# A change to a kernel

A Trainium2 kernel in raw Bass. Each change is traced through the code before it is run; then its result is given, and at the end why.

## The inputs

From the reference program:

~~~python
kernel_name = 'mk_vit_tower_d1_tok_img4096_r4_0de3b4'
~~~

The reference program's inputs, by name, type and shape:

~~~text
x: float32 [64, 128, 64, 2]
L0_tok_log_dt: float32 [128]
L0_tok_B: float32 [128, 64, 2]
L0_tok_inv_A_real: float32 [128, 64]
L0_tok_A_imag: float32 [128, 64]
L0_attn_wq: float32 [1024, 1024]
L0_attn_wk: float32 [256, 1024]
L0_attn_wv: float32 [256, 1024]
L0_attn_wo: float32 [1024, 1024]
L0_ffn_W_base: float32 [1024, 1024]
L0_ffn_b_base: float32 [1024]
L0_ffn_lora_A: float32 [16, 8, 1024]
L0_ffn_lora_B: float32 [16, 1024, 8]
L0_ffn_router_W: float32 [16, 1024]
L0_ffn_router_b: float32 [16]
L0_ffn_domain_prior: float32 [16]
L0_ffn_active: int32 [4]
~~~

## The kernel

This version passes the check below. Parts that the changes do not touch are left out, as marked.

~~~python
import math
from contextlib import ExitStack
import concourse.bass as bass
import numpy as np
from concourse import mybir
P = 128
ALU = mybir.AluOpType
ACT = mybir.ActivationFunctionType
AX_X = mybir.AxisListType.X
F32 = mybir.dt.float32
F16 = mybir.dt.float16
I32 = mybir.dt.int32
CB, T, NS, D = 64, 128, 64, 1024
L0 = 256
L1 = D // L0
CH = 8
NCH = T // CH
HQ, HKV, HD = 32, 8, 32
GR = HQ // HKV
KC = D // P
NQKV = (HQ + 2 * HKV) * HD
NQ, NO = NQKV // P, D // P
NE, NA, R = 16, 4, 8
AR = NA * R + NA
ROUND = 12582912.0
TURN = 6.2831850
XS = 512.0
LSHIFT = 2.0 ** -20
EPS = 1e-5
NEG = -3e38
SCALING = 2.0
C_ID, C_Q, C_L0, C_MASK, C_COS, C_SIN, C_E = 0, 128, 129, 385, 513, 545, 577
C_DR = C_E + 1
C_OWN = C_DR + R
C_ONE = C_OWN + 1
C_ALL = C_ONE + 1
def constants():
# ... lines 38 to 41 left out
    c[:, C_MASK:C_MASK + T] = np.where(np.arange(T)[None, :] <= np.arange(T)[:, None], 0.0, NEG)
    inv = (1.0 / np.float32(10000.0) ** (np.arange(0, HD, 2, dtype=np.float32) / HD)).astype(np.float32)
    ang = (np.arange(T, dtype=np.float32)[:, None] * inv[None, :]).astype(np.float32)
    cos, sin = np.cos(ang.astype(np.float64)), np.sin(ang.astype(np.float64))
    c[:, C_COS:C_COS + HD] = np.concatenate([cos, cos], 1).astype(np.float32) * LSHIFT
    c[:, C_SIN:C_SIN + HD] = np.concatenate([-sin, sin], 1).astype(np.float32) * LSHIFT
    c[0:NE, C_E] = np.arange(NE)
    c[:, C_DR:C_DR + R] = (np.arange(P)[:, None] % R) == np.arange(R)[None, :]
# ... lines 50 to 52 left out
def token_kernel(nc, sem, x, log_dt, b_re_im, inv_a, a_imag, const, ident, w, tok_h):
    with ExitStack() as ctx:
        def sb(name, shape, dt=F32):
            return ctx.enter_context(nc.sbuf_tensor(name, shape, dt))
        def pb(name, shape, dt=F32):
            return ctx.enter_context(nc.psum_tensor(name, shape, dt))
# ... lines 59 to 69 left out
        th = sb("th", [P, NS])
        wmag = sb("wmag", [P, L1 - 1, NS])
        wre = sb("wre", [P, L1 - 1, NS])
        wim = sb("wim", [P, L1 - 1, NS])
        tmp = sb("tmp", [P, 18, NS])
        gre = sb("gre", [P, L1, NS])
        gim = sb("gim", [P, L1, NS])
        mix = sb("mix", [P, 6, L1 - 1, NS])
        NT = 2 * L1 + 2
        tab_h = sb("tab_h", [P, NT, P])
        tab_c = tab_h[:, :, :].rearrange("p t (n a) -> p a t n", a=2)
        tab = sb("tab", [P, NT, P])
        tabc = sb("tabc", [P, 2, NT, CH])
        xc = sb("xc", [P, 2, CH // 2, NS, 2])
        xs = sb("xs", [P, 2, CH // 2, NS, 2])
        u = sb("u", [P, 2, CH, L0])
        k = sb("k", [P, CH, L0])
        v = sb("v", [P, 2, CH, L0])
        z = sb("z", [P, 2, CH, L1, CB])
        c2 = sb("c2", [P, CH, CB])
        z2 = sb("z2", [P, CH, L1, CB])
        part_max = sb("part_max", [P, 2, NCH])
        kout = ctx.enter_context(nc.sbuf_tensor("kout", [P, 2, 4, 2, L0], F32, side="right"))
        ct1 = pb("ct1", [P, 2, CH, CB])
        ct2 = pb("ct2", [P, 2, CH, CB])
        kps = [pb(f"kps{i}", [P, 2, L0]) for i in range(4)]
        tps = [ct1, ct2]
        s_tabin = sem("tables_loaded")
        s_xin = [sem(f"x_loaded{i}") for i in range(2)]
        s_kst = w["k_stored"]
        s_at = sem("act_table_step")
        s_dt = sem("dve_table_step")
        s_whole = sem("table_whole_turns")
        s_tabh = sem("tables_ready")
        s_tt = sem("tables_turned")
        s_tev = sem("tables_copied")
        s_tabc = sem("chunk_tables")
        s_swap = sem("x_swapped")
        s_ct = sem("c_turned")
        s_u = sem("turns_ready")
        s_k = sem("whole_turns")
        s_f = sem("fraction_ready")
        s_e = sem("decay_ready")
# ... lines 113 to 118 left out
        s_kp = sem("k_in_psum")
        s_part = sem("maxima_of_parts")
        s_kev = sem("k_copied")
        x_v = x.rearrange("c (j e) n r -> e c j (n r)", e=2)
        out_v = tok_h.rearrange("c h (q e l) -> e c h q l", e=2, l=L0)
        def chunks(eng, body):
            body(-1, 1)
            body(0, 0)
            body(1, 1)
            with eng.Fori(1, NCH // 2 - 2) as pair:
                body(pair * 2, 0)
                body(pair * 2 + 1, 1)
            for ch in range(NCH - 4, NCH):
                body(ch, ch % 2)
        def exists(ch):
            return not isinstance(ch, int) or 0 <= ch < NCH
        def by_step(c):
            return c.unsqueeze(2).to_broadcast([P, CH, L1, CB])
        def by_column(row, r):
            return tabc[:, r, row:row + L1].rearrange("p m h -> p h m").unsqueeze(3).to_broadcast([P, CH, L1, CB])
        block = ctx.enter_context(nc.Block())
        @block.sync
        def _(sp):
            sp.dma_start(const[:, :], ident).then_inc(s_tabin, 16)
            sp.dma_start(ldt[:, :], log_dt.rearrange("(h a) -> h a", a=1)).then_inc(s_tabin, 16)
            sp.dma_start(iar[:, :], inv_a).then_inc(s_tabin, 16)
            sp.dma_start(aim[:, :], a_imag).then_inc(s_tabin, 16)
            sp.dma_start(bri[:, :, :], b_re_im).then_inc(s_tabin, 16)
            def load_x(ch, r):
                for e in range(2):
                    sp.dma_start(xc[e * CB:(e + 1) * CB, r],
                                 x_v[e, :, bass.ds(ch * (CH // 2), CH // 2), :]).then_inc(s_xin[r], 16)
            load_x(0, 0)
            load_x(1, 1)
            at = 0
            for name in ("wq", "wk", "wv"):
                n = w[name].shape[0] // P
                sp.dma_start(w["raw_a"][:, at:at + n], w[name].rearrange("(i p) k -> p i k", p=P)).then_inc(w["qkv_in"], 16)
                at += n
            for h in range(HQ):
                at = h // 16 * 512 + h % GR * P + h // GR % 4 * HD
                sp.dma_start(w["raw_b"][:, :, at:at + HD],
                             w["wo"].rearrange("(i p) k -> p i k", p=P)[:, :, h * HD:(h + 1) * HD]).then_inc(w["wo_in"], 16)
            def body(ch, r):
                if not exists(ch):
                    return
                if exists(ch + 2):
                    sp.wait_ge(s_ct, ch + 1)
                    load_x(ch + 2, r)
                for g in range(CH // 4):
                    sp.wait_ge(s_kev, ch * CH + g * 4 + 4)
                    for e in range(2):
                        sp.dma_start(out_v[e, :, bass.ds(ch * CH + g * 4, 4)],
                                     kout[e * CB:(e + 1) * CB, g % 2]).then_inc(s_kst[g % 2], 16)
            chunks(sp, body)
        @block.gpsimd
        def _(pool):
            def swap(ch, r):
                pool.wait_ge(s_xin[r], (ch - r) * 16 + 32)
                if exists(ch - 2):
                    pool.wait_ge(s_ct, ch - 1)
                for a in range(2):
                    ins = nc.gpsimd.tensor_tensor(xs[:, r, :, :, a], xc[:, r, :, :, 1 - a],
                                                  const[:, C_ONE:C_ONE + 1].unsqueeze(1).to_broadcast([P, CH // 2, NS]), ALU.mult)
                ins.then_inc(s_swap, 1)
            def body(ch, r):
                if not exists(ch):
                    pool.wait_ge(s_tabin, 80)
                    swap(0, 0)
                    swap(1, 1)
                if not exists(ch + 1):
                    return
                nxt = 1 - r
                pool.wait_ge(s_c2, ch + 2)
                pool.wait_ge(s_tabc, ch + 2)
                if exists(ch):
                    pool.wait_ge(s_z, ch + 1)
                nc.gpsimd.tensor_tensor(z2[:, :], by_step(c2[:, :, :]), by_column(L1, nxt), ALU.mult).then_inc(s_z2, 1)
                pool.wait_ge(s_z2, ch + 2)
                pool.wait_ge(s_z1, ch + 2)
                nc.gpsimd.tensor_tensor(z[:, nxt], z[:, nxt], z2[:, :], ALU.add).then_inc(s_z, 1)
                if exists(ch) and exists(ch + 2):
                    swap(ch + 2, r)
            chunks(pool, body)
            pool.wait_ge(w["s_mx"], 2)
            nc.gpsimd.partition_all_reduce(w["mxa"][:, 0:2], w["mx"][:, 0:2], P,
                                           bass.bass_isa.ReduceOp.max).then_inc(w["s_all"], 1)
        @block.scalar
        def _(act):
            def step(ins):
                ins.then_inc(s_at, 1)
            act.wait_ge(s_tabin, 80)
            step(nc.scalar.activation(dt[:, :], ldt[:, :], ACT.Exp))
            step(nc.scalar.activation(ear[:, :], iar[:, :], ACT.Exp))
            act.wait_ge(s_dt, 1)
            step(nc.scalar.activation(e0[:, :], re[:, :], ACT.Exp))
            step(nc.scalar.activation(th[:, :], re[:, :], ACT.Tanh, scale=0.5))
            for m in range(1, L1):
                step(nc.scalar.activation(wmag[:, m - 1], re[:, :], ACT.Exp, scale=float(m * L0)))
            act.wait_ge(s_dt, 11)
            step(nc.scalar.activation(sines[:, :, :], turns[:, :, :], ACT.Sin, scale=TURN))
            act.wait_ge(s_tt, 2)
            half = NT // 2
            for i in range(2):
                nc.scalar.activation(tab[:, i * half:(i + 1) * half, :],
                                     tps[i][:, :, :, :].rearrange("p r a b -> p (r a b)")[:, 0:half * P]
                                     .rearrange("p (a b) -> p a b", b=P), ACT.Copy).then_inc(s_tev, 1)
            def body(ch, r):
                def decay(nxt):
                    act.wait_ge(s_tabc, ch + 2)
                    if exists(ch - 1):
                        act.wait_ge(s_kp, ch * CH)
                    for h in range(CH):
                        ins = nc.scalar.activation(v[:, nxt, h], const[:, C_L0:C_L0 + L0], ACT.Exp,
                                                   scale=tabc[:, nxt, NT - 2, h:h + 1])
                    ins.then_inc(s_e, 1)
                def sine(nxt):
                    act.wait_ge(s_f, ch + 2)
                    nc.scalar.activation(u[:, nxt], u[:, nxt], ACT.Sin, scale=TURN).then_inc(s_sin, 1)
                def copies(h0, h1):
                    for h in range(h0, h1):
                        act.wait_ge(s_kp, ch * CH + h + 1)
                        if h % 4 == 0 and (not isinstance(ch, int) or ch >= 1):
                            act.wait_ge(s_kst[h // 4 % 2], ch * 32)
                        nc.scalar.activation(kout[:, h // 4 % 2, h % 4], kps[h % 4][:, :, :], ACT.Copy).then_inc(s_kev, 1)
                parts = (decay, sine) if r else (sine, decay)
                if exists(ch + 1):
                    act.wait_ge(s_ct, ch + 2)
                    if exists(ch):
                        act.wait_ge(s_z2, ch + 1)
                    nc.scalar.activation(c2[:, :, :], ct2[:, 1 - r], ACT.Copy).then_inc(s_c2, 1)
                    parts[0](1 - r)
                if exists(ch):
                    copies(0, 3)
                if exists(ch + 1):
                    parts[1](1 - r)
                if exists(ch):
                    copies(3, CH)
            chunks(act, body)
        @block.vector
        def _(dve):
            n = [0]
            def step(ins):
                n[0] += 1
                ins.then_inc(s_dt, 1)
                dve.wait_ge(s_dt, n[0])
            V = nc.vector
            TS, TT, STT = V.tensor_scalar, V.tensor_tensor, V.scalar_tensor_tensor
# ... lines 267 to 324 left out
            def body(ch, r):
                nxt = 1 - r
                if exists(ch + 1):
                    if exists(ch - 1):
                        dve.wait_ge(s_e, ch)
                        dve.wait_ge(s_z2, ch)
                    V.tensor_copy(tabc[:, nxt], tab[:, :, bass.ds((ch + 1) * CH, CH)]).then_inc(s_tabc, 1)
                    dve.wait_ge(s_tabc, ch + 2)
                    for h in range(CH):
                        ins = TS(u[:, nxt, h], const[:, C_L0:C_L0 + L0], tabc[:, nxt, NT - 1, h:h + 1],
                                 const[:, C_Q:C_Q + 1], ALU.mult, ALU.add)
                    ins.then_inc(s_u, 1)
                    dve.wait_ge(s_u, ch + 2)
                    TS(k[:, :], u[:, nxt], ROUND, -ROUND, ALU.add, ALU.add).then_inc(s_k, 1)
                    dve.wait_ge(s_k, ch + 2)
                    TT(u[:, nxt], u[:, nxt], k[:, :], ALU.subtract).then_inc(s_f, 1)
                if exists(ch):
                    dve.wait_ge(s_e, ch + 1)
                    dve.wait_ge(s_sin, ch + 1)
                    TT(v[:, r], v[:, r], u[:, r], ALU.mult).then_inc(s_v, 1)
                if exists(ch + 1):
                    dve.wait_ge(s_ct, ch + 2)
                    if exists(ch - 1):
                        dve.wait_ge(s_kp, ch * CH)
                    TT(z[:, nxt], by_step(ct1[:, nxt]), by_column(0, nxt), ALU.mult).then_inc(s_z1, 1)
                if exists(ch):
                    for i, (raw, come, all_in) in enumerate(((w["raw_a"], w["qkv_in"], 48), (w["raw_b"], w["wo_in"], 16 * HQ))):
                        if not isinstance(ch, int) or ch < 2:
                            dve.wait_ge(come, all_in)
                        n_part = raw.shape[1] * D // NCH
                        V.tensor_reduce(part_max[:, i, bass.ds(ch, 1)],
                                        raw[:, :, :].rearrange("p i k -> p (i k)")[:, bass.ds(ch * n_part, n_part)],
                                        AX_X, ALU.max, apply_absolute_value=True).then_inc(s_part, 1)
            chunks(dve, body)
            dve.wait_ge(s_part, 2 * NCH)
            for i in range(2):
                V.tensor_reduce(w["mx"][:, i:i + 1], part_max[:, i], AX_X, ALU.max).then_inc(w["s_mx"], 1)
        @block.tensor
        def _(pe):
            idt = const[:, C_ID:C_ID + P]
            pe.wait_ge(s_tabh, 1)
            for i in range(NT):
                half = NT // 2
                ps = tps[i // half][:, :, :, :].rearrange("p r a b -> p (r a b)")
                ins = nc.tensor.transpose(ps[:, i % half * P:(i % half + 1) * P], tab_h[:, i], idt)
                if i % half == half - 1:
                    ins.then_inc(s_tt, 1)
            pe.wait_ge(s_tev, 2)
            def turn_c(ch, r):
                pe.wait_ge(s_swap, ch + 1)
                if exists(ch - 2):
                    pe.wait_ge(s_z1, ch - 1)
                    pe.wait_ge(s_c2, ch - 1)
                for j in range(CH // 2):
                    for src, dst in ((xc, ct1), (xs, ct2)):
                        ins = nc.tensor.transpose(dst[:, r, 2 * j:2 * j + 2].rearrange("p a b -> p (a b)"),
                                                  src[:, r, j], idt)
                ins.then_inc(s_ct, 1)
            def body(ch, r):
                if exists(ch):
                    pe.wait_ge(s_z, ch + 1)
                    pe.wait_ge(s_v, ch + 1)
                    for h in range(CH):
                        if h >= 4 or exists(ch - 1):
                            pe.wait_ge(s_kev, ch * CH + (h - 3))
                        for q in range(2):
                            ins = nc.tensor.matmul(kps[h % 4][:, q], z[:, r, h, 2 * q:2 * q + 2].rearrange("p a b -> p (a b)"),
                                                   v[:, r, h], start=True, stop=True)
                        ins.then_inc(s_kp, 1)
                    if exists(ch + 2):
                        turn_c(ch + 2, r)
                else:
                    turn_c(0, 0)
                    turn_c(1, 1)
            chunks(pe, body)
S_QKV, S_O, S_B, S_AR, S_LB, U_SC, U_O, U_B, U_AR, U_L, P_QKV, P_O, P_B, P_AR, P_LB, N_SCALES = range(16)
def prepare_weights(nc, sem, w, keep):
    with ExitStack() as ctx:
        def sb(name, shape, dt=F32):
            return ctx.enter_context(nc.sbuf_tensor(name, shape, dt))
        def pb(name, shape, dt=F32):
            return ctx.enter_context(nc.psum_tensor(name, shape, dt))
        const, id16, scal, minus_half = keep["const"], keep["id16"], keep["scal"], keep["minus_half"]
        raw_a, raw_b = w["raw_a"], w["raw_b"]
        spare = keep["b_lo"][:, :, :].rearrange("p c n -> p (c n)").bitcast(F32).rearrange("p (i n) -> p i n", i=4)
        la, rw, lbt = spare[:, 0], spare[0:NE, 1], spare[:, 2]
# ... lines 411 to 418 left out
        prs = sb("prs", [P, NA])
        mx, mxa = w["mx"], w["mxa"]
        ring = [pb(f"wt{i}", [P, 4, P]) for i in range(4)]
        ps_ar = pb("ps_ar", [P, KC, AR])
        ps_b = pb("ps_b", [P, 2, 512])
        ps_p = pb("ps_p", [P, 2, NA])
        s_in = [w["qkv_in"], w["wo_in"], sem("w_base_loaded"), sem("lora_b_loaded")]
        s_small = sem("small_weights_loaded")
        s_hot = sem("one_hots_step")
        s_sel = sem("selection_ready")
        s_all = w["s_all"]
        s_lmx = sem("later_maxima_by_partition")
        s_sc = sem("scale_step")
        s_pr = sem("priors_step")
# ... lines 433 to 439 left out
        jobs = []
        for i in range(NQ):
            for a in range(2):
                jobs.append((raw_a, i, a, "qkv"))
        for i in range(NO):
            for a in range(2):
                jobs.append((raw_b, i, a, "o"))
        for i in range(NO):
            for a in range(2):
                jobs.append((raw_a, i, a, "b"))
        TENSOR = {"qkv": 0, "o": 1, "b": 2}
        J_HOT, J_AR, J_LB, J_PICK, J_END = 14, 16, 2 * NQ, 2 * NQ + 6, 2 * NQ + 2 * NO
        block = ctx.enter_context(nc.Block())
        @block.sync
        def _(sp):
            for done in w["k_stored"]:
                sp.wait_ge(done, T // 8 * 32)
            sp.dma_start(la[:, :], w["lora_a"].rearrange("e r k -> (e r) k")).then_inc(s_small, 16)
            sp.dma_start(rw[:, :], w["router_w"]).then_inc(s_small, 16)
            sp.dma_start(acti[:, :], w["active"].rearrange("(o a) -> o a", o=1).to_broadcast([P, NA])).then_inc(s_small, 16)
            sp.dma_start(prb[:, 0:1], w["prior"].rearrange("(e o) -> e o", o=1)).then_inc(s_small, 16)
            sp.dma_start(prb[:, 1:2], w["router_b"].rearrange("(e o) -> e o", o=1)).then_inc(s_small, 16)
            sp.dma_start(keep["bias"][:, :], w["b_base"].rearrange("(o n) -> o n", o=1).to_broadcast([P, D])).then_inc(s_small, 16)
            for c in range(KC):
                sp.dma_start(lb[:, c], w["lora_b"][:, c * P:(c + 1) * P, :].rearrange("e o r -> o e r")).then_inc(s_in[3], 16)
            half = NO // 2
            for i in range(2):
                sp.wait_ge(s_wt, 2 * half * (i + 1))
                sp.dma_start(raw_a[:, i * half:(i + 1) * half],
                             w["wb"][i * half * P:(i + 1) * half * P].rearrange("(i p) k -> p i k", p=P)).then_inc(s_in[2], 16)
        @block.gpsimd
        def _(pool):
            nc.gpsimd.memset(minus_half[:, :], -0.5)
            nc.gpsimd.memset(keep["shift"][:, :], LSHIFT).then_inc(s_cst, 1)
            pool.wait_ge(s_lmx, 1)
            nc.gpsimd.partition_all_reduce(mxa[:, 2:3], mx[:, 2:3], P, bass.bass_isa.ReduceOp.max).then_inc(s_all, 1)
            pool.wait_ge(s_lmx, 3)
            nc.gpsimd.partition_all_reduce(mxa[:, 3:5], mx[:, 3:5], P, bass.bass_isa.ReduceOp.max).then_inc(s_all, 1)
        @block.scalar
        def _(act):
            nc.scalar.activation(id16[:, :], const[:, C_ID:C_ID + P], ACT.Copy).then_inc(s_cst, 1)
            def high(j):
                raw, i, a, name = jobs[j]
                if i == 0 and a == 0:
                    act.wait_ge(s_scal[TENSOR[name]], 1)
                act.wait_ge(s_wt, j + 1)
                nc.scalar.activation(keep[name + "_hi"][:, 4 * a:4 * a + 4, i * P:(i + 1) * P], ring[j % 4][:, :, :],
                                     ACT.Copy, scale=scal[:, S_QKV + TENSOR[name]:S_QKV + TENSOR[name] + 1]).then_inc(s_whi, 1)
            for j in range(J_LB):
                high(j)
            act.wait_ge(s_lbt, 1)
            nc.scalar.activation(lbt[:, :], ps_b[:, :, :].rearrange("p a b -> p (a b)"), ACT.Copy).then_inc(s_lbt, 1)
            for j in range(J_LB, J_END):
                high(j)
            act.wait_ge(s_pr, 1)
            nc.scalar.activation(prs[:, :], prs[:, :], ACT.Ln).then_inc(s_pr, 1)
            act.wait_ge(s_scal[3], 1)
            act.wait_ge(s_ps, 3)
            nc.scalar.activation(keep["lbs"][:, :], ps_b[:, :, :].rearrange("p a b -> p (a b)"), ACT.Copy,
                                 scale=scal[:, S_LB:S_LB + 1]).then_inc(s_lbt, 1)
            nc.scalar.activation(keep["ar_hi"][:, :, :], ps_ar[:, :, :], ACT.Copy,
                                 scale=scal[:, S_AR:S_AR + 1]).then_inc(s_lbt, 1)
            for j in range(J_END, len(jobs)):
                high(j)
        @block.vector
        def _(dve):
            V = nc.vector
            TS, TT, STT = V.tensor_scalar, V.tensor_tensor, V.scalar_tensor_tensor
            n = [0]
            k = [0]
            def scale_step(ins):
                n[0] += 1
                ins.then_inc(s_sc, 1)
                dve.wait_ge(s_sc, n[0])
            def hot_step(ins):
                k[0] += 1
                ins.then_inc(s_hot, 1)
                dve.wait_ge(s_hot, k[0])
            def absmax(col, src):
                V.tensor_reduce(mx[:, col:col + 1], src, mybir.AxisListType.XY, ALU.max,
                                apply_absolute_value=True).then_inc(s_lmx, 1)
            def powers(c0, c1):
                m, p, s = mxa[:, c0:c1], scal[:, P_QKV + c0:P_QKV + c1], scal[:, c0:c1]
                scale_step(TS(m, m, 2.0 ** -20, None, ALU.max))
                scale_step(TS(p.bitcast(I32), m.bitcast(I32), 0x7F800000, None, ALU.bitwise_and))
                scale_step(TS(s.bitcast(I32), p.bitcast(I32), -1.0, float((127 + 14 + 127) << 23), ALU.mult, ALU.add))
            def col(i):
                return scal[:, i:i + 1]
            def low(j):
                raw, i, a, name = jobs[j]
                dve.wait_ge(s_whi, j + 1)
                cut = (slice(None), slice(4 * a, 4 * a + 4), slice(i * P, (i + 1) * P))
                STT(keep[name + "_lo"][cut], ring[j % 4][:, :, :], col(S_QKV + TENSOR[name]), keep[name + "_hi"][cut],
                    ALU.mult, ALU.subtract).then_inc(s_wlo, 1)
            dve.wait_ge(s_all, 1)
            powers(0, 1)
            scale_step(TT(col(U_SC), col(P_QKV), col(P_QKV), ALU.mult))
            TS(col(U_SC), col(U_SC), -1.0 / math.sqrt(HD) / 64.0, None, ALU.mult).then_inc(s_scal[0], 1)
            for j in range(J_HOT):
                low(j)
            dve.wait_ge(s_small, 96)
            hot_step(V.tensor_copy(actf[:, :], acti[:, :]))
            hot_step(TS(hot[:, :], actf[0:NE, :], const[0:NE, C_E:C_E + 1], None, ALU.is_equal))
            hot_step(TS(own[:, :], actf[:, :], const[:, C_OWN:C_OWN + 1], None, ALU.is_equal))
            for i in range(4):
                hot_step(TT(sel[:, i], own[:, :].unsqueeze(2).to_broadcast([P, NA, R]),
                            const[:, C_DR:C_DR + R].unsqueeze(1).to_broadcast([P, NA, R]), ALU.mult))
            for i in range(2):
                ins = TS(prw[:, i], const[0:NE, C_L0:C_L0 + P], 0.0, prb[:, i:i + 1], ALU.mult, ALU.add)
            ins.then_inc(s_sel, 1)
            for j in range(J_HOT, 2 * NQ):
                low(j)
            powers(1, 2)
            STT(col(U_O), col(P_QKV), 2.0 ** -17, col(P_O), ALU.mult, ALU.mult).then_inc(s_scal[1], 1)
            dve.wait_ge(s_ps, 1)
            TS(prs[:, :], ps_p[:, 0], 1e-12, None, ALU.add).then_inc(s_pr, 1)
            for j in range(2 * NQ, J_LB + 2):
                low(j)
            dve.wait_ge(s_in[2], 32)
            absmax(2, raw_a[:, 0:NO, :])
            for j in range(J_LB + 2, J_PICK):
                low(j)
            dve.wait_ge(s_ps, 3)
            absmax(3, ps_ar[:, :, :])
            absmax(4, ps_b[:, :, :])
            for j in range(J_PICK, J_END):
                low(j)
            dve.wait_ge(s_all, 3)
            powers(2, 3)
            TS(col(U_B), col(P_B), 2.0 ** -14 / XS, None, ALU.mult).then_inc(s_scal[2], 1)
            powers(3, 5)
            scale_step(TS(col(U_AR), col(P_AR), 2.0 ** -14 / XS, None, ALU.mult))
            STT(col(U_L), col(P_AR), SCALING * 2.0 ** -17, col(P_LB), ALU.mult, ALU.mult).then_inc(s_scal[3], 1)
            dve.wait_ge(s_pr, 2)
            TT(keep["lp"][:, :], prs[:, :], ps_p[:, 1], ALU.add)
            dve.wait_ge(s_lbt, 4)
            for i in (1, 3):
                rows = slice(32 * i, 32 * i + 32)
                STT(keep["lbs"][rows, :], ps_b[rows].rearrange("p a b -> p (a b)"), scal[rows, S_LB:S_LB + 1],
                    keep["lbs"][rows, :], ALU.mult, ALU.subtract)
            STT(keep["ar_lo"][:, :, :], ps_ar[:, :, :], col(S_AR), keep["ar_hi"][:, :, :], ALU.mult, ALU.subtract)
            for j in range(J_END, len(jobs)):
                low(j)
        @block.tensor
        def _(pe):
            idt = const[:, C_ID:C_ID + P]
            def turn(j):
                raw, i, a, name = jobs[j]
                if i == 0 and a == 0:
                    pe.wait_ge(s_in[TENSOR[name]], {"qkv": 48, "o": 16 * HQ, "b": 32}[name])
                if j >= 4:
                    pe.wait_ge(s_wlo, j - 3)
                for c in range(4):
                    ins = nc.tensor.transpose(ring[j % 4][:, c], raw[:, i, (4 * a + c) * P:(4 * a + c + 1) * P], idt)
                ins.then_inc(s_wt, 1)
            for j in range(J_AR):
                turn(j)
            pe.wait_ge(s_sel, 1)
            for i in range(2):
                ins = nc.tensor.matmul(ps_p[:, i], prw[:, i], hot[:, :], start=True, stop=True)
            ins.then_inc(s_ps, 1)
            for c in range(KC):
                turn(J_AR + c)
                nc.tensor.matmul(ps_ar[:, c, 0:NA * R], la[:, c * P:(c + 1) * P],
                                 sel[:, 0].rearrange("p a r -> p (a r)"), start=True, stop=True)
                ins = nc.tensor.matmul(ps_ar[:, c, NA * R:AR], rw[:, c * P:(c + 1) * P], hot[:, :], start=True, stop=True)
            ins.then_inc(s_ps, 1)
            pe.wait_ge(s_in[3], 16 * KC)
            for c in range(KC):
                ins = nc.tensor.transpose(ps_b[:, c // 4, c % 4 * P:(c % 4 + 1) * P], lb[:, c].rearrange("p e r -> p (e r)"), idt)
            ins.then_inc(s_lbt, 1)
            for j in range(J_LB, J_PICK):
                turn(j)
            pe.wait_ge(s_lbt, 2)
            for i in range(2):
                ins = nc.tensor.matmul(ps_b[:, i], sel[:, :, :, :].rearrange("p i a r -> p (i a r)"),
                                       lbt[:, i * 512:(i + 1) * 512], start=True, stop=True)
            ins.then_inc(s_ps, 1)
            for j in range(J_PICK, len(jobs)):
                turn(j)
def tower(nc, sem, tok_h, keep, out):
    with ExitStack() as ctx:
        def sb(name, shape, dt=F32):
            return ctx.enter_context(nc.sbuf_tensor(name, shape, dt))
        def pb(name, shape, dt=F32):
            return ctx.enter_context(nc.psum_tensor(name, shape, dt))
# ... lines 626 to 633 left out
        xt_lo = sb("xt_lo", [P, KC, P], F16)
        rope_a = sb("rope_a", [P, 2, 16, HD])
        rope_b = sb("rope_b", [P, 2, 16, HD])
        heads = sb("heads", [P, 5, 8, P], F16)
        stack = sb("stack", [P, 5, 8, P], F16)
        v_next = sb("v_next", [P, HKV * HD])
        v_cur = sb("v_cur", [P, HKV * HD])
        marks = sb("marks", [P, 4])
        masked = sb("masked", [P, 2, GR, T])
        negmax = sb("negmax", [P, 2, GR])
        probs = sb("probs", [P, 2, GR, T])
        sums = sb("sums", [P, 2, GR])
        rsum = sb("rsum", [P, 2, GR])
        probs_t = sb("probs_t", [P, 4, GR * T])
        at_hi = sb("at_hi", [P, 2, GR, T], F16)
        at_lo = sb("at_lo", [P, 2, GR, T], F16)
        hres = sb("hres", [P, D])
        r = sb("r", [P, D])
# ... lines 652 to 666 left out
        zt = sb("zt", [P, P], F16)
        score = [pb(f"score{i}", [P, GR, T]) for i in range(2)]
        turned = pb("turned", [P, GR, T])
        pv = pb("pv", [P, GR, T])
        bank_a = [pb(f"bank_a{i}", [P, 512]) for i in range(2)]
        bank_b = [pb(f"bank_b{i}", [P, 512]) for i in range(2)]
# ... lines 673 to 722 left out
        MADE = {"k": 1, 0: 2, 1: 3, 2: 4, 3: 5}
        TURNED = {0: 1, 1: 2, "k": 3, 2: 4, 3: 5}
        def turns(eng, turn):
            for b in range(-2, 3):
                turn(b, b >= 0, b >= -1, True, b >= 1, b >= 2)
            with eng.Fori(3, CB - 2) as b:
                turn(b, True, True, True, True, True)
            for b in range(CB - 2, CB + 2):
                turn(b, b < CB, b < CB - 1, False, b <= CB, True)
        def some(n):
            return not isinstance(n, int) or n > 0
        def await_(eng, s, n):
            if some(n):
                eng.wait_ge(s, n)
        block = ctx.enter_context(nc.Block())
        @block.sync
        def _(sp):
            def turn(b, attention, qkv, norm, rest, finish):
                if norm:
                    await_(sp, s_xn, b + 2)
                    sp.dma_start(hin[:, :], tok_h[bass.ds(b + 2, 1)].rearrange("o t k -> (o t) k")).then_inc(s_hin, 16)
                if finish:
                    sp.wait_ge(s_lev, (b - 1) * 2)
                    sp.dma_start(out[bass.ds(b - 2, 1)].rearrange("o t k -> (o t) k"), r[:, :]).then_inc(s_out, 16)
                if attention:
                    await_(sp, s_wev, b * 2)
                    sp.dma_start(hres[:, :], tok_h[bass.ds(b, 1)].rearrange("o t k -> (o t) k")).then_inc(s_hres, 16)
            turns(sp, turn)
            sp.wait_ge(s_out, CB * 16)
        @block.gpsimd
        def _(pool):
            def turn(b, attention, qkv, norm, rest, finish):
                def normalise(u):
                    pool.wait_ge(s_rec, b * 8 + (u + 1))
                    pool.wait_ge(s_exp, b * 8 + (u + 1))
                    p = probs[:, u % 2]
                    nc.gpsimd.tensor_tensor(p, p, rsum[:, u % 2].unsqueeze(2).to_broadcast([P, GR, T]),
                                            ALU.mult).then_inc(s_norm, 1)
                def rope(j):
                    n, a, hs = b + 1, j % 2, 8 if j == 0 else 16
                    pool.wait_ge(s_rope, n * 3 + (j + 1))
                    nc.gpsimd.tensor_tensor(rope_a[:, a, 0:hs], rope_a[:, a, 0:hs], rope_b[:, a, 0:hs],
                                            ALU.add).then_inc(s_rope2, 1)
                if attention:
                    normalise(0)
                if norm:
                    pool.wait_ge(s_bn1, (b + 2) * 4 + 4)
                    nc.gpsimd.tensor_tensor(rstd1[:, :], var1[:, :], minus_half[:, :], ALU.pow).then_inc(s_rstd1, 1)
                if attention:
                    pool.wait_ge(s_vev, b + 1)
                    await_(pool, s_pv, b * 2)
                    nc.gpsimd.tensor_tensor(v_cur[:, :], v_next[:, :], shift[:, :].to_broadcast([P, HKV * HD]),
                                            ALU.mult).then_inc(s_v, 1)
                    normalise(1)
                    normalise(2)
                if qkv:
                    rope(0)
                if attention:
                    normalise(3)
                if rest:
                    pool.wait_ge(s_bn2, b * 4)
                    nc.gpsimd.tensor_tensor(rstd2[:, :], var2[:, :], minus_half[:, :], ALU.pow).then_inc(s_rstd2, 1)
                if attention:
                    normalise(4)
                if qkv:
                    rope(1)
                if attention:
                    normalise(5)
                if qkv:
                    rope(2)
                if attention:
                    normalise(6)
                if rest:
                    pool.wait_ge(s_yn, b)
                    nc.gpsimd.tensor_tensor(r[:, :], r[:, :], keep["bias"][:, :], ALU.add).then_inc(s_bias, 1)
                if attention:
                    normalise(7)
            turns(pool, turn)
        @block.scalar
        def _(act):
            A = nc.scalar.activation
            def turn(b, attention, qkv, norm, rest, finish):
                n, m, p = b + 1, b + 2, b - 1
                def exps(u):
                    act.wait_ge(s_max, b * 8 + (u + 1))
                    if u >= 2 or some(b):
                        act.wait_ge(s_turn, b * 8 + (u - 1))
                        act.wait_ge(s_rec, b * 8 + (u - 1))
                    for g in range(GR):
                        ins = A(probs[:, u % 2, g], masked[:, u % 2, g], ACT.Exp, bias=negmax[:, u % 2, g:g + 1],
                                scale=-1.0, accum_out=sums[:, u % 2, g:g + 1])
                    ins.then_inc(s_exp, 1)
                def copy_turned(c, u):
                    act.wait_ge(s_turn, c * 8 + (u + 1))
                    if u >= 4 or some(c):
                        act.wait_ge(s_pv, c * 2 + u // 4)
                    A(probs_t[:, u % 4], turned[:, :, :].rearrange("p g t -> p (g t)"), ACT.Copy).then_inc(s_tev, 1)
                def attention_high(c, a):
                    act.wait_ge(s_pv, c * 2 + (a + 1))
                    await_(act, s_w, c * 2)
                    A(at_hi[:, a], pv[:, :, :], ACT.Copy).then_inc(s_ahi, 1)
                def heads_high(c):
                    job = 0 if c == "k" else c // 2 + 1
                    act.wait_ge(s_rope2, n * 3 + (job + 1))
                    if some(n):
                        act.wait_ge(s_st, n * 5 - (5 - TURNED[c]))
                    if c == "k":
                        src = rope_a[:, 0, 0:8].unsqueeze(2).to_broadcast([P, 8, 2, HD])
                        dst = heads[:, 4].rearrange("p h (s w d) -> p h s w d", s=2, w=2)[:, :, :, 0]
                    else:
                        src = rope_a[:, job % 2, c % 2 * 8:c % 2 * 8 + 8].unsqueeze(2).to_broadcast([P, 8, 2, HD])
                        dst = heads[:, c, :, 0:2 * HD].rearrange("p h (s d) -> p h s d", s=2)
                    A(dst, src, ACT.Copy).then_inc(s_hhi, 1)
                def copy_stack(of, c):
                    at = 4 if c == "k" else c
                    act.wait_ge(s_st, of * 5 + TURNED[c])
                    if some(of):
                        act.wait_ge(s_score, of * 8 - (8 - min(2 * at + 2, 8)))
                    A(stack[:, at], bank_a[0 if c == 2 else 1][:, :].bitcast(F16).rearrange("p (h t) -> p h t", t=T),
                      ACT.Copy).then_inc(s_sev, 1)
                def high(dst, bank, i, ready, count, free, used, done):
                    act.wait_ge(ready, count + (i + 1))
                    await_(act, free, used)
                    A(dst[:, 4 * i:4 * i + 4], bank[:, :].rearrange("p (c t) -> p c t", c=4), ACT.Copy).then_inc(done, 1)
                def x_high(i):
                    high(xt_hi, bank_a[0], i, s_xt, m * 2, s_q, m * 2, s_xhi)
                def y_high(i):
                    high(yt_hi, bank_b[i], i, s_yt, p * 2, s_ff, p * 2, s_yhi)
# ... lines 851 to 862 left out
                if qkv:
                    act.wait_ge(s_kv, n + 1)
                    await_(act, s_v, n)
                    A(v_next[:, :], bank_a[0][:, HKV * HD:2 * HKV * HD], ACT.Copy).then_inc(s_vev, 1)
                if attention:
                    exps(2)
# ... lines 869 to 914 left out
        def _(dve):
            V = nc.vector
            TS, TT, STT = V.tensor_scalar, V.tensor_tensor, V.scalar_tensor_tensor
            def col(i):
                return scal[:, i:i + 1]
            def turn(b, attention, qkv, norm, rest, finish):
                n, m, p, f = b + 1, b + 2, b - 1, b - 2
                def maxima(u):
                    dve.wait_ge(s_score, b * 8 + (u + 1))
                    if u >= 2 or some(b):
                        dve.wait_ge(s_exp, b * 8 + (u - 1))
                    V.memset(marks[:, u % 2:u % 2 + 1], 0.0)
                    for g in range(GR):
                        ins = V.tensor_tensor_reduce(masked[:, u % 2, g], score[u % 2][:, g], const[:, C_MASK:C_MASK + T],
                                                     col(U_SC), 3e38, ALU.add, ALU.min, negmax[:, u % 2, g:g + 1])
                    ins.then_inc(s_max, 1)
                def invert(u):
                    dve.wait_ge(s_exp, b * 8 + (u + 1))
                    if u >= 2 or some(b):
                        dve.wait_ge(s_norm, b * 8 + (u - 1))
                    V.reciprocal(rsum[:, u % 2], sums[:, u % 2]).then_inc(s_rec, 1)
                def attention_low(c, a):
                    dve.wait_ge(s_ahi, c * 2 + (a + 1))
                    await_(dve, s_w, c * 2)
                    TT(at_lo[:, a], pv[:, :, :], at_hi[:, a], ALU.subtract).then_inc(s_alo, 1)
# ... lines 940 to 959 left out
                def heads_low(c):
                    dve.wait_ge(s_hhi, n * 5 + MADE[c])
                    if c == "k":
                        at, full = 4, rope_a[:, 0, 0:8]
                        dst = heads[:, 4].rearrange("p h (s w d) -> p h s w d", s=2, w=2)[:, :, :, 1]
                    else:
                        at, full = c, rope_a[:, (c // 2 + 1) % 2, c % 2 * 8:c % 2 * 8 + 8]
                        dst = heads[:, c, :, 2 * HD:4 * HD].rearrange("p h (s d) -> p h s d", s=2)
                    hi = heads[:, at, :, 0:HD].unsqueeze(2).to_broadcast([P, 8, 2, HD])
                    TT(dst, full.unsqueeze(2).to_broadcast([P, 8, 2, HD]), hi, ALU.subtract).then_inc(s_heads, 1)
                def norm_stats(src, stats, mv, var, mark, s_bn, c, last):
                    for i in range(2):
                        if last is not None:
                            last(i)
                        V.bn_stats(stats[:, i], src[:, i * 512:(i + 1) * 512]).then_inc(s_bn, 1)
                    dve.wait_ge(s_bn, c * 4 + 2)
                    V.memset(mark, 0.0)
                    V.bn_aggr(mv[:, :], stats[:, :, :].rearrange("p a b -> p (a b)")).then_inc(s_bn, 1)
                    dve.wait_ge(s_bn, c * 4 + 3)
                    TS(var[:, :], mv[:, 1:2], EPS, 1.0 / (XS * XS), ALU.add, ALU.mult).then_inc(s_bn, 1)
                def low(dst, hi, bank, i, s_hi, count, done):
                    dve.wait_ge(s_hi, count + (i + 1))
                    TT(dst[:, 4 * i:4 * i + 4], bank[:, :].rearrange("p (c t) -> p c t", c=4), hi[:, 4 * i:4 * i + 4],
                       ALU.subtract).then_inc(done, 1)
                def add_wo(i):
                    dve.wait_ge(s_w, p * 2 + (i + 1))
                    if i == 0:
                        dve.wait_ge(s_hres, b * 16)
                        await_(dve, s_out, p * 16)
                    cut = slice(i * 512, (i + 1) * 512)
                    STT(r[:, cut], bank_b[1 - i][:, :], col(U_O), hres[:, cut], ALU.mult, ALU.add).then_inc(s_wev, 1)
                    dve.wait_ge(s_wev, p * 2 + (i + 1))
                def add_out(i, bank, scale, ready, before, count, done):
                    dve.wait_ge(ready, f * 2 + (i + 1))
                    dve.wait_ge(before, count)
                    cut = slice(i * 512, (i + 1) * 512)
                    STT(r[:, cut], bank[:, :], col(scale), r[:, cut], ALU.mult, ALU.add).then_inc(done, 1)
# ... lines 997 to 1061 left out
                if rest:
                    dve.wait_ge(s_ar, b)
                    STT(logit[:, :], bank_b[0][:, NA * R:AR], col(U_AR), keep["lp"][:, :], ALU.mult, ALU.add).then_inc(s_zd, 1)
                    dve.wait_ge(s_zd, p * 4 + 1)
                    V.tensor_reduce(lmax[:, :], logit[:, :], AX_X, ALU.max, negate=True).then_inc(s_lmax, 1)
                if attention:
                    invert(6)
# ... lines 1069 to 1095 left out
        def _(pe):
            MM = nc.tensor.matmul
            idt = const[:, C_ID:C_ID + P]
            def turn(b, attention, qkv, norm, rest, finish):
                n, m, p, f = b + 1, b + 2, b - 1, b - 2
                def scores(u):
                    if u in (0, 4, 6):
                        pe.wait_ge(s_sev, b * 5 + {0: TURNED["k"], 4: TURNED[2], 6: TURNED[3]}[u])
                    if u >= 2 or some(b):
                        pe.wait_ge(s_max, b * 8 + (u - 1))
                    for g in range(GR):
                        h = u * GR + g
                        ins = MM(score[u % 2][:, g], stack[:, h // 8, h % 8], stack[:, 4, u], start=True, stop=True)
                    ins.then_inc(s_score, 1)
                def turn_probs(c, u):
                    pe.wait_ge(s_norm, c * 8 + (u + 1))
                    if u > 0 or some(c):
                        pe.wait_ge(s_tev, c * 8 + u)
                    for g in range(GR):
                        ins = nc.tensor.transpose(turned[:, g], probs[:, u % 2, g], idt)
                    ins.then_inc(s_turn, 1)
# ... lines 1117 to 1129 left out
                def dense(bank, lhs, name, cols, part, done):
                    hi, lo = keep[name + "_hi"], keep[name + "_lo"]
                    for c in range(4 * part, 4 * part + 4):
                        for i, (x, w) in enumerate(((lhs[0], hi), (lhs[0], lo), (lhs[1], hi))):
                            ins = MM(bank, x(c), w[:, c, cols], start=(c == 0 and i == 0), stop=(c == KC - 1 and i == 2))
                    if part == 1:
                        ins.then_inc(done, 1)
                def by_chunk(t):
                    return lambda c: t[:, c]
# ... lines 1139 to 1141 left out
                def kv(part):
                    if part == 0:
                        pe.wait_ge(s_xhi, n * 2 + 2)
                        pe.wait_ge(s_xlo, n * 2 + 2)
                        if some(n):
                            pe.wait_ge(s_sev, b * 5 + TURNED[2])
                    dense(bank_a[0][:, :], xt, "qkv", slice(1024, 1536), part, s_kv)
                def q(j, part):
                    if j == 0 and part == 0:
                        await_(pe, s_sev, n * 5)
                    elif part == 0:
                        pe.wait_ge(s_rope, n * 3 + 1)
                        pe.wait_ge(s_vev, n + 1)
                    dense(bank_a[1 - j][:, :], xt, "qkv", slice(j * 512, (j + 1) * 512), part, s_q)
                def wo(j, part):
                    if j == 0 and part == 0:
                        pe.wait_ge(s_ahi, p * 2 + 2)
                        pe.wait_ge(s_alo, p * 2 + 2)
                    if part == 0 and some(p):
                        pe.wait_ge(s_lev, p * 2 - (1 - j))
                    dense(bank_b[1 - j][:, :], at, "o", slice(j * 512, (j + 1) * 512), part, s_w)
                def turn_heads(of, c, free):
                    pe.wait_ge(s_heads, of * 5 + MADE[c])
                    for s, count in free:
                        pe.wait_ge(s, count)
                    bank = bank_a[0 if c == 2 else 1][:, :].bitcast(F16)
                    for h in range(8):
                        ins = nc.tensor.transpose(bank[:, h * T:(h + 1) * T], heads[:, 4 if c == "k" else c, h], id16[:, :])
                    ins.then_inc(s_st, 1)
                def turn_norm(src, bank, i, done):
                    for c in range(4):
                        ins = nc.tensor.transpose(bank[:, c * T:(c + 1) * T], src[:, (4 * i + c) * P:(4 * i + c + 1) * P], idt)
                    ins.then_inc(done, 1)
                def ffn(j, part):
                    dense(bank_b[1 - j][:, :], yt, "b", slice(j * 512, (j + 1) * 512), part, s_ff)
                def lora(j):
                    pe.wait_ge(s_fev, f * 2 + (j + 1))
                    MM(bank_b[1 - j][:, :], zt[:, :], keep["lbs"][:, j * 512:(j + 1) * 512],
                       start=True, stop=True).then_inc(s_lo, 1)
                if attention:
                    scores(0)
# ... lines 1183 to 1283 left out
def vit_tower_kernel(nc, x, log_dt, b_re_im, inv_a, a_imag, wq, wk, wv, wo, wb, b_base, lora_a, lora_b,
                     router_w, router_b, prior, active, const_in, out):
    tok_h = nc.dram_tensor("tok_h", [CB, T, D], F32).ap()
    with ExitStack() as ctx:
        def sem(name):
            return ctx.enter_context(nc.semaphore(name))
        def sb(name, shape, dt=F32):
            return ctx.enter_context(nc.sbuf_tensor(name, shape, dt))
        const = sb("const", [P, C_ALL])
        raw_scope = ctx.enter_context(ExitStack())
        raw_a = raw_scope.enter_context(nc.sbuf_tensor("raw_a", [P, NQ, D], F32, side="right"))
        raw_b = raw_scope.enter_context(nc.sbuf_tensor("raw_b", [P, NO, D], F32, side="right"))
        weights = {"wq": wq, "wk": wk, "wv": wv, "wo": wo, "wb": wb, "b_base": b_base, "lora_a": lora_a,
                   "lora_b": lora_b, "router_w": router_w, "router_b": router_b, "prior": prior, "active": active,
                   "raw_a": raw_a, "raw_b": raw_b, "qkv_in": sem("qkv_loaded"), "wo_in": sem("wo_loaded"),
                   "k_stored": [sem(f"k_stored{i}") for i in range(2)],
                   "mx": sb("mx", [P, 5]), "mxa": sb("mxa", [P, 5]), "s_mx": sem("maxima_by_partition"),
                   "s_all": sem("maxima")}
# ... lines 1302 to 1311 left out
_INS = ['x', 'L0_tok_log_dt', 'L0_tok_B', 'L0_tok_inv_A_real', 'L0_tok_A_imag', 'L0_attn_wq', 'L0_attn_wk', 'L0_attn_wv',
        'L0_attn_wo', 'L0_ffn_W_base', 'L0_ffn_b_base', 'L0_ffn_lora_A', 'L0_ffn_lora_B', 'L0_ffn_router_W',
        'L0_ffn_router_b', 'L0_ffn_domain_prior', 'L0_ffn_active']
def kernel(**inputs):
# ... lines 1316 to 1321 left out
    for name in _INS:
        a = _np.ascontiguousarray(inputs[name])
        arrays[f"in_{name}_dram"] = a
        args.append(nc.dram_tensor(f"in_{name}_dram", a.shape, _mybir.dt.from_np(a.dtype), kind="ExternalInput").ap())
    arrays["constants_dram"] = constants()
    args.append(nc.dram_tensor("constants_dram", (P, C_ALL), F32, kind="ExternalInput").ap())
    args.append(nc.dram_tensor("out_0_dram", (CB, T, D), F32, kind="ExternalOutput").ap())
# ... lines 1329 to 1332 left out
~~~

## The check

Each version is built for the chip and then run in the instruction-level simulator with its race detector on. The run must end, and the outputs must be finite and agree with the reference within bounds. A version can fail by a data race, a semaphore race, a deadlock, NaN or inf, wrong values, a read of memory that it has not written, or a refusal by the build. The simulator fills memory that was never written with NaN and refuses most reads of bytes that still belong to an earlier tile.

## Change 1, to the kernel above

~~~diff
--- before.py
+++ after.py
@@ -88,7 +88,7 @@
         z = sb("z", [P, 2, CH, L1, CB])
         c2 = sb("c2", [P, CH, CB])
         z2 = sb("z2", [P, CH, L1, CB])
-        part_max = sb("part_max", [P, 2, NCH])
+        part_max = sb("part_max", [P, NCH])
         kout = ctx.enter_context(nc.sbuf_tensor("kout", [P, 2, 4, 2, L0], F32, side="right"))
         ct1 = pb("ct1", [P, 2, CH, CB])
         ct2 = pb("ct2", [P, 2, CH, CB])
@@ -155,10 +155,6 @@
                 n = w[name].shape[0] // P
                 sp.dma_start(w["raw_a"][:, at:at + n], w[name].rearrange("(i p) k -> p i k", p=P)).then_inc(w["qkv_in"], 16)
                 at += n
-            for h in range(HQ):
-                at = h // 16 * 512 + h % GR * P + h // GR % 4 * HD
-                sp.dma_start(w["raw_b"][:, :, at:at + HD],
-                             w["wo"].rearrange("(i p) k -> p i k", p=P)[:, :, h * HD:(h + 1) * HD]).then_inc(w["wo_in"], 16)
             def body(ch, r):
                 if not exists(ch):
                     return
@@ -200,8 +196,8 @@
                 if exists(ch) and exists(ch + 2):
                     swap(ch + 2, r)
             chunks(pool, body)
-            pool.wait_ge(w["s_mx"], 2)
-            nc.gpsimd.partition_all_reduce(w["mxa"][:, 0:2], w["mx"][:, 0:2], P,
+            pool.wait_ge(w["s_mx"], 1)
+            nc.gpsimd.partition_all_reduce(w["mxa"][:, 0:1], w["mx"][:, 0:1], P,
                                            bass.bass_isa.ReduceOp.max).then_inc(w["s_all"], 1)
         @block.scalar
         def _(act):
@@ -217,6 +213,10 @@
                 step(nc.scalar.activation(wmag[:, m - 1], re[:, :], ACT.Exp, scale=float(m * L0)))
             act.wait_ge(s_dt, 11)
             step(nc.scalar.activation(sines[:, :, :], turns[:, :, :], ACT.Sin, scale=TURN))
+            for h in range(HQ):
+                at = h // 16 * 512 + h % GR * P + h // GR % 4 * HD
+                act.dma_start(w["raw_b"][:, :, at:at + HD],
+                             w["wo"].rearrange("(i p) k -> p i k", p=P)[:, :, h * HD:(h + 1) * HD]).then_inc(w["wo_in"], 16)
             act.wait_ge(s_tt, 2)
             half = NT // 2
             for i in range(2):
@@ -348,17 +348,15 @@
                         dve.wait_ge(s_kp, ch * CH)
                     TT(z[:, nxt], by_step(ct1[:, nxt]), by_column(0, nxt), ALU.mult).then_inc(s_z1, 1)
                 if exists(ch):
-                    for i, (raw, come, all_in) in enumerate(((w["raw_a"], w["qkv_in"], 48), (w["raw_b"], w["wo_in"], 16 * HQ))):
-                        if not isinstance(ch, int) or ch < 2:
-                            dve.wait_ge(come, all_in)
-                        n_part = raw.shape[1] * D // NCH
-                        V.tensor_reduce(part_max[:, i, bass.ds(ch, 1)],
-                                        raw[:, :, :].rearrange("p i k -> p (i k)")[:, bass.ds(ch * n_part, n_part)],
-                                        AX_X, ALU.max, apply_absolute_value=True).then_inc(s_part, 1)
+                    if not isinstance(ch, int) or ch < 2:
+                        dve.wait_ge(w["qkv_in"], 48)
+                    n_part = NQ * D // NCH
+                    V.tensor_reduce(part_max[:, bass.ds(ch, 1)],
+                                    w["raw_a"][:, :, :].rearrange("p i k -> p (i k)")[:, bass.ds(ch * n_part, n_part)],
+                                    AX_X, ALU.max, apply_absolute_value=True).then_inc(s_part, 1)
             chunks(dve, body)
-            dve.wait_ge(s_part, 2 * NCH)
-            for i in range(2):
-                V.tensor_reduce(w["mx"][:, i:i + 1], part_max[:, i], AX_X, ALU.max).then_inc(w["s_mx"], 1)
+            dve.wait_ge(s_part, NCH)
+            V.tensor_reduce(w["mx"][:, 0:1], part_max[:, :], AX_X, ALU.max).then_inc(w["s_mx"], 1)
         @block.tensor
         def _(pe):
             idt = const[:, C_ID:C_ID + P]
@@ -471,9 +469,10 @@
         def _(pool):
             nc.gpsimd.memset(minus_half[:, :], -0.5)
             nc.gpsimd.memset(keep["shift"][:, :], LSHIFT).then_inc(s_cst, 1)
-            pool.wait_ge(s_lmx, 1)
-            nc.gpsimd.partition_all_reduce(mxa[:, 2:3], mx[:, 2:3], P, bass.bass_isa.ReduceOp.max).then_inc(s_all, 1)
-            pool.wait_ge(s_lmx, 3)
+            for i in (1, 2):
+                pool.wait_ge(s_lmx, i)
+                nc.gpsimd.partition_all_reduce(mxa[:, i:i + 1], mx[:, i:i + 1], P, bass.bass_isa.ReduceOp.max).then_inc(s_all, 1)
+            pool.wait_ge(s_lmx, 4)
             nc.gpsimd.partition_all_reduce(mxa[:, 3:5], mx[:, 3:5], P, bass.bass_isa.ReduceOp.max).then_inc(s_all, 1)
         @block.scalar
         def _(act):
@@ -547,8 +546,11 @@
             for i in range(2):
                 ins = TS(prw[:, i], const[0:NE, C_L0:C_L0 + P], 0.0, prb[:, i:i + 1], ALU.mult, ALU.add)
             ins.then_inc(s_sel, 1)
+            dve.wait_ge(s_in[1], 16 * HQ)
+            absmax(1, raw_b[:, :, :])
             for j in range(J_HOT, 2 * NQ):
                 low(j)
+            dve.wait_ge(s_all, 2)
             powers(1, 2)
             STT(col(U_O), col(P_QKV), 2.0 ** -17, col(P_O), ALU.mult, ALU.mult).then_inc(s_scal[1], 1)
             dve.wait_ge(s_ps, 1)
@@ -564,7 +566,7 @@
             absmax(4, ps_b[:, :, :])
             for j in range(J_PICK, J_END):
                 low(j)
-            dve.wait_ge(s_all, 3)
+            dve.wait_ge(s_all, 4)
             powers(2, 3)
             TS(col(U_B), col(P_B), 2.0 ** -14 / XS, None, ALU.mult).then_inc(s_scal[2], 1)
             powers(3, 5)
~~~

### Trace

1. Hunks in order.
   - `part_max` shrinks from [P, 2, NCH] to [P, NCH].
   - The 32 `wo` loads into `raw_b` leave the sync queue.
   - Pool's first all-reduce waits `s_mx` 1 and covers column 0 only.
   - The scalar queue gains the 32 loads, after the `sines` activation.
   - The vector loop reduces `raw_a` only, so `s_part` reaches NCH and `s_mx` reaches 1.
   - In `prepare_weights`, Pool reduces columns 1 and 2 one at a time on `s_lmx` 1 and 2, then 3:5 on `s_lmx` 4.
   - Vector adds a wait on `s_in[1]`, `absmax(1, raw_b)` and `s_all` 2; the later `s_all` 3 becomes 4.

2. `part_max` and `s_part`. `chunks` calls body(-1), body(0), body(1), a Fori over pairs 1 to 5 (chunks 2 to 11), then 12 to 15. With `exists(ch)` this gives 16 reduces, NCH = 128/8 = 16.
   - The first trip writes column 0 from `raw_a` elements 0 to 767, since `n_part` = 12*1024/16 = 768. Chunk 7 covers 5376 to 6143. Chunk 15 covers 11520 to 12287, the last element of 12*1024.
   - `dve.wait_ge(s_part, NCH)` needs 16 and gets exactly 16. All 16 columns are written before `part_max[:, :]` is read.
   - Output [P, 1] matches an X reduce of [P, 768] and of [P, 16].

3. Is `raw_a` loaded before those reads? Three loads each add 16 to `qkv_in`, and chunks 0 and 1 wait for 48. Later chunks follow in the same vector stream, so that wait covers them. The total of 48 can only be met when all three have landed, as the Trainium skill's DMA page says of the full increment.

4. The moved loads. `act.dma_start(...)` is a plain copy with no cast or transpose. The DMA page lists the scalar queue as a hardware-descriptor issuer, so the operand forms that were legal on sync stay legal. Each load moves [128, 8, 32] fp32: 1024 runs of 128 bytes over 16 engines, about 64 descriptors per engine, far under 65,535.
   - The target columns `h // 16 * 512 + h % GR * P + h // GR % 4 * HD` run over 2 x 4 x 4 blocks of 32. For h = 0 this is 0, for h = 5 it is 128+32 = 160, for h = 31 it is 512+384+96 = 992. All 1024 columns are covered once, so the 32 DMAs do not overlap.
   - Neighbours on the scalar queue: before them `sines`, after them `act.wait_ge(s_tt, 2)`. The loads wait on nothing, so they cannot hold the stream in a cycle. They carry no `s_at` increment, so the step counts are unaffected.

5. Does any reader of `raw_b` now run ahead of the loads? The old vector wait `wo_in` 512 inside the token kernel is gone, together with the reads it guarded. The remaining readers printed are:
   - `absmax(1, raw_b[:, :, :])`, preceded by `dve.wait_ge(s_in[1], 16 * HQ)`, and `s_in[1]` is `w["wo_in"]`;
   - PE transposes of the "o" jobs, preceded in `turn` by `pe.wait_ge(s_in[TENSOR[name]], ... "o": 16 * HQ)`.
   
   Both need 512 = 32 x 16, reached only when every load is complete. Partial counts from loads in flight together therefore do not matter.

6. May these loads be in flight past the end of the token block, onto bytes reused by someone else? `raw_b` comes from `raw_scope`, opened in `vit_tower_kernel` outside the token kernel, and `prepare_weights` still takes `raw_b` from `w`. So its bytes are not given back between the two. The close of `raw_scope` is among the lines left out of `vit_tower_kernel`; `prepare_weights` reads `raw_b` in any case, so the scope must outlive it, and its waits need 512.

7. Column 0 of the maxima. Vector writes `mx[:, 0:1]` with one `s_mx` increment; Pool waits 1 and reduces to `mxa[:, 0:1]`, `s_all` = 1. In the next block `dve.wait_ge(s_all, 1)` precedes `powers(0, 1)`, which touches only column 0 of `mxa`. That fits.

8. Column 1 and onward, run by hand. Vector order is absmax(1), lows 14 to 23, `wait s_all 2`, powers(1, 2), absmax(2), absmax(3), absmax(4).
   - absmax(1): `s_lmx` 1. Pool i=1 passes, writes `mxa[:, 1:2]`, `s_all` 2.
   - Vector passes `s_all` 2 and runs `powers(1, 2)` on `mxa` column 1, now filled.
   - absmax(2): `s_lmx` 2. Pool i=2 reads `mx[:, 2:3]`, the column just written, `s_all` 3.
   - absmax(3) and absmax(4): `s_lmx` 3, 4. Pool waits 4, reduces 3:5, `s_all` 4. Vector waits 4, then powers(2, 3) and powers(3, 5).
   
   Each Pool wait index equals the column whose absmax is the matching increment. `s_all` 2 cannot be met early, because its second increment needs absmax(1), which follows the vector's `s_all` 1 wait.

9. Could Pool writes and vector in-place writes on `mxa` collide? `powers(1, 2)` writes column 1 after `s_all` 2. Pool's next write is column 2, released by absmax(2), later in the vector stream. Different bytes, and ordered as well. Consecutive Pool instructions are not a barrier between cores, by the GPSIMD page, but these reduces use disjoint columns and the later ones do not read earlier outputs.

10. Deadlock through the new vector waits? At `wait s_in[1]` the vector has done lows 0 to 13 and raised `s_sel`. The loads depend on no one, so it passes. At `wait s_all 2` Pool needs only `s_lmx` 1, already raised. Pool's memsets come first and wait on nothing.
    - The scalar engine's first "o" job, j = 24, waits `s_scal[1]`, raised by the STT after powers(1, 2). Lows 14 to 23 need only highs of "qkv", released by `s_scal[0]`. No cycle.
    - SP's wb loads need `s_wt` 8 and 16; turn(15) needs `s_wlo` 12, below the 14 lows done first.

11. `absmax(1)` operand legality: [P, 8, 1024] fp32 in SBUF, reduced XY to [P, 1], the same shape as `absmax(2, raw_a[:, 0:NO, :])`. PE reading `raw_b` at the same time is a read beside a read. Nothing writes `raw_b` after its loads in the printed lines.

12. Values. The max of |wo| over the whole row, then across partitions, equals the earlier max of 16 partial maxima. `S_O`, `P_O` and `U_O` come out the same, and `U_O` reads `P_QKV` from powers(0, 1) and `P_O` after its scale step. Space: `part_max` shrinks by 64 bytes and no other buffer grows.

13. Weighing: no fault was found in counts, order, bounds or legality. The riskiest new access is `absmax(1, raw_b[:, :, :])` against loads now issued from the scalar queue and possibly in flight past the token block; `dve.wait_ge(s_in[1], 16 * HQ)` closes it. The forecast is a pass.

Verdict before the run: it passes the check (chance of passing: 92 in 100).

### Result

The version passed the check.

## Why change 1 passed

A near version failed with a data race:

~~~text
RaceCondition: Single-core race (core 0)
READ(mxa) without proper synchronization with prior op WRITE(mxa) which is Pool instruction #76, but this READ is only synchronized with Pool instructions through #75.
Prior Instruction I-1417 :  PL PartitionAllReduce wait:S[later_maxima_by_partition]>=4 out=[dt.float32@mxa_set+3:[[5, 128], [1, 2]]] in=[dt.float32@mx_set+3:[[5, 128], [1, 2]]] isa_opcode=240 verify=True op_name=PartitionAllReduce _channels=128 _reduce_op=ReduceOp.max  update:S[maxima]++1
[cut]
~~~

From that version to this one:

~~~diff
--- before.py
+++ after.py
@@ -567,5 +567,5 @@
             for j in range(J_PICK, J_END):
                 low(j)
-            dve.wait_ge(s_all, 3)
+            dve.wait_ge(s_all, 4)
             powers(2, 3)
             TS(col(U_B), col(P_B), 2.0 ** -14 / XS, None, ALU.mult).then_inc(s_scal[2], 1)
~~~

The easiest place to break was the count on `s_all`. The column 1 reduce became a separate Pool instruction, so four reduces now raise `s_all`: `mxa[:, 0:1]` gives 1, the two trips of `for i in (1, 2):` give 2 and 3, and `mxa[:, 3:5]` gives 4. Vector reads columns 3 and 4 in `powers(3, 5)`, so the wait above it must ask for the fourth increment. `dve.wait_ge(s_all, 4)` does.

The near version differs only there, with `dve.wait_ge(s_all, 3)`. Its message names the unordered write as I-1417, Pool instruction #76: the PartitionAllReduce that waits for `later_maxima_by_partition` 4 and writes two columns at `mxa_set+3`. The read is covered only through #75, likely the column 2 reduce. The reading instruction is cut off; it is likely the first step of `powers(3, 5)`.

The rule comes from the code and the message: a wait orders a reader only after the increments it counts. Before this change three reduces raised `s_all`, so 3 included the last. On a chip the near version could read maxima not yet reduced; the lows between `absmax(4)` and the wait may hide that (not run).

The trace in hindsight. The forecast was right. Step 8 decided it: it counted `s_all` through 4 and placed the vector wait of 4 before `powers(2, 3)` and `powers(3, 5)`. Step 13 ranked the `raw_b` loads as the riskiest access, while the near failure lay in the count that step 8 had closed. 

Step 6 rested partly on the close of `raw_scope`, which is left out, and said so. The pass settles in the simulator the doubts about loads issued from the scalar queue, the life of `raw_b` and the vector waits of step 10. It settles nothing about the chip.

To carry over. When one reduce on a counted semaphore is split in two, recount every later wait on that semaphore and check that it still includes the increment of the last write its readers need.
